# A change to a kernel

A Trainium2 kernel in raw Bass. Each change is traced through the code before it is run; then its result is given, and at the end why.

## The inputs

From the reference program:

~~~python
kernel_name = 'mk_decoder_preln_d2_seqx_r8_58d4a9'
~~~

The reference program's inputs, by name, type and shape:

~~~text
x: float32 [4, 512, 128]
ctx_1024: float32 [4, 32, 128]
fside_BxSxS2_0: float32 [4, 512, 32]
mask_Bx1xS2_ik0: int32 [4, 1, 32]
mask_BxSxS2_ik1: int32 [4, 512, 32]
L0_attn_w_qkv: float32 [128, 384]
L0_attn_wo: float32 [128, 128]
L0_attn_lambda_q1: float32 [8]
L0_attn_lambda_q2: float32 [8]
L0_attn_lambda_k1: float32 [8]
L0_attn_lambda_k2: float32 [8]
L0_attn_norm_w: float32 [16, 8]
L0_ffn_gate_w: float32 [8, 128]
L0_ffn_gate_up_proj: float32 [8, 128, 256]
L0_ffn_down_proj: float32 [8, 128, 128]
L1_attn_Wq: float32 [128, 1024]
L1_attn_Wk: float32 [128, 256]
L1_attn_Wv: float32 [128, 256]
L1_attn_Wo: float32 [1024, 128]
L1_xattn_wq_k: float32 [128, 128]
L1_xattn_wq_b: float32 [128]
L1_xattn_wk_k: float32 [128, 128]
L1_xattn_wk_b: float32 [128]
L1_xattn_wv_k: float32 [128, 128]
L1_xattn_wv_b: float32 [128]
L1_xattn_wo_k: float32 [128, 128]
L1_xattn_wo_b: float32 [128]
L1_ffn_wg_red: float32 [16, 128]
L1_ffn_wg: float32 [8, 16]
L1_ffn_w1: float32 [8, 128, 512]
L1_ffn_b1: float32 [8, 512]
L1_ffn_w2: float32 [8, 512, 128]
L1_ffn_b2: float32 [8, 128]
~~~

## The kernel

This version passes the check below. Parts that the changes do not touch are left out, as marked.

~~~python
from contextlib import ExitStack
import concourse.bass as bass
from concourse import mybir
F32 = mybir.dt.float32
BF16 = mybir.dt.bfloat16
I32 = mybir.dt.int32
ALU = mybir.AluOpType
ACT = mybir.ActivationFunctionType
AX_X = mybir.AxisListType.X
P = 128
B, S, D = 4, 512, 128
SB = S // P
# ... lines 13 to 23 left out
def wait(eng, sem, value):
    if isinstance(value, int) and value <= 0:
        return
    eng.wait_ge(sem, value)
def spread(ap, axis, n):
    ap = ap.unsqueeze(axis)
    shape = list(ap.shape)
    shape[axis] = n
    return ap.broadcast_to(shape)
class Scope:
# ... lines 34 to 40 left out
    def sb(self, name, shape, dt=F32):
        return self.ctx.enter_context(self.nc.sbuf_tensor(f"{self.prefix}_{name}", shape, dt))
    def ps(self, name, shape, dt=F32):
        return self.ctx.enter_context(self.nc.psum_tensor(f"{self.prefix}_{name}", shape, dt))
# ... lines 45 to 56 left out
class LayerNorm:
    EPS = 1e-5
    def __init__(self, sc, g, psum, rows=None, tag="ln"):
# ... lines 60 to 77 left out
    def gpsimd(self, pool, batches=range(B)):
        for b in batches:
            t = slice(SB * b, SB * b + SB)
# ... lines 81 to 98 left out
    def scalar(self, act, batches=range(B)):
        for b in batches:
            act.wait_ge(self.turned, b + 1)
            act.activation(self.g.XT[:, b * S:(b + 1) * S], self.psum[b % len(self.psum)][:, :], ACT.Copy
                           ).then_inc(self.xt, 1)
    def vector_copy(self, dve, b):
        dve.wait_ge(self.turned, b + 1)
        dve.tensor_copy(self.g.XT[:, b * S:(b + 1) * S], self.psum[b % len(self.psum)][:, :]).then_inc(self.xt, 1)
# ... lines 107 to 128 left out
def stage_project0(nc, g, dram, out):
    with ExitStack() as ctx:
        sc = Scope(nc, ctx, "p0")
        bank = [sc.ps(f"bank{i}", [P, 512]) for i in range(2)]
        ln = LayerNorm(sc, g, [sc.ps(f"ln{i}", [P, 512]) for i in range(2)])
# ... lines 134 to 147 left out
        def placements(n, which, part):
            buf = {"hi": hi, "mid": mid, "lo": lo}[part]
            tok, slots, col = {"q": (g.q_tok, Q_SLOTS, 0), "k": (g.k_tok, K_SLOTS, D)}[which]
            units = slice(QUADS * (n // SB), QUADS * (n // SB) + QUADS)
            dst = tok[:, units, n % SB, :].rearrange("p g (j s d) -> p g j s d", s=W0 // HALF, d=HALF)
            src = buf[:, n % 2, col:col + D].rearrange("p (g j d) -> p g j d", g=QUADS, d=HALF)
            return [(dst[:, :, :, s0:s0 + step * (count - 1) + 1:step, :], spread(src, 3, count))
# ... lines 155 to 159 left out
        def _(sp):
# ... lines 161 to 169 left out
            for n in ("wk", "wv", "wq", "wo"):
# ... lines 171 to 179 left out
        def _(pool):
# ... lines 181 to 186 left out
            pool.tensor_copy(g.ident16[:, :], g.ident[:, :]).then_inc(const, 1)
# ... lines 188 to 221 left out
        def _(pe):
# ... lines 223 to 225 left out
            for n in range(NT):
# ... lines 227 to 230 left out
                pe.matmul(bank[n % 2][:, 0:3 * D], g.XT[:, n * P:(n + 1) * P], wqkv[:, :],
# ... lines 232 to 263 left out
def stage_attention0(nc, g):
    with ExitStack() as ctx:
        sc = Scope(nc, ctx, "a0")
        rows = [sc.ps(f"rows{i}", [P, 2, S]) for i in range(2)]
        turned = [sc.ps(f"turned{i}", [P, S]) for i in range(3)]
        acc = sc.ps("acc", [P, S])
        rows16 = [r[:, 0, :].bitcast(BF16) for r in rows]
        turned16 = [t[:, :].bitcast(BF16) for t in turned]
        qk = [sc.sb(f"qk{i}", [P, 2, S], BF16) for i in range(3)]
        q2 = [sc.sb(f"q2{i}", [P, S], BF16) for i in range(2)]
        qs = [sc.sb(f"qs{i}", [P, SB, 4 * W0], BF16) for i in range(2)]
        probs = sc.sb("probs", [P, 8, S])
        HW = HD0 + 1
        vg = [sc.sb(f"vg{i}", [P, SB, 2, 32]) for i in range(2)]
        nmax = [sc.sb(f"nmax{i}", [P, SB, 4]) for i in range(2)]
        left = sc.sb("left", [P, SB, 4])
        none = sc.sb("none", [P, SB, 4])
        o_sb = sc.sb("o_sb", [P, S])
# ... lines 282 to 284 left out
        both = sc.sb("both", [P, 2, SB, 2, HD0])
# ... lines 286 to 300 left out
        diag = sc.sb("diag", [P, B, SB, D])
# ... lines 302 to 320 left out
        N = UNITS
        SIX = 6
        CHAIN = 9
        LOOPED = (4, N - 4)
        def run(eng, body):
            first, rounds = 7, (N - 1 - 7) // SIX
            for i in range(-1, first):
                body(i, 0)
            with eng.Fori(0, rounds) as r:
                for u in range(SIX):
                    body(first + u, r)
            for i in range(first + SIX * rounds, N + 3):
# ... lines 333 to 358 left out
        def _(sp):
# ... lines 360 to 368 left out
            for t in range(SB):
                sp.dma_start(diag[KEYS * t:KEYS * t + KEYS, :, t, :],
# ... lines 371 to 375 left out
        def _(pe):
# ... lines 377 to 387 left out
            def row_pair(at, what, i, r):
# ... lines 389 to 393 left out
                for jj in range(2):
                    j = (p % 2) * 2 + jj
                    q = slice(32 * j, 32 * j + 32)
# ... lines 397 to 399 left out
            def qk_turn(i, r):
                n = row_item(i, ("turn", 0))
                wait(pe, row_out, n - 1 + ROWS * r)
                for half, tok in enumerate((g.q_tok, g.k_tok)):
                    for t in range(SB):
                        last = pe.transpose(rows16[n % 2][:, half * S + t * P:half * S + (t + 1) * P],
                                            tok[:, i + 1 + SIX * r, t, :], g.ident16[:, :])
                last.then_inc(row_in, 1)
            def turn_tile(i, r, k):
# ... lines 409 to 413 left out
                q = slice(32 * j, 32 * j + 32)
# ... lines 415 to 424 left out
            def shift_turn(i, r):
# ... lines 426 to 428 left out
                for t in range(SB):
                    last = pe.transpose(turned16[n % 3][:, t * P:(t + 1) * P], qs[i % 2][:, t, :], g.ident16[:, :])
# ... lines 431 to 450 left out
            def logits_of(b):
                ln.ready(pe, b)
                for t in range(SB):
                    n = SB * b + t
                    last = pe.matmul(own[b][:, t * KEYS:(t + 1) * KEYS], g.XT[:, n * P:(n + 1) * P],
                                     g.ctx_t[:, KEYS * b:KEYS * b + KEYS], start=True, stop=True)
                last.then_inc(s_lg, 1)
            def cross_of(b):
# ... lines 459 to 466 left out
                pe.matmul(c_out[b % 2], cwt[:, b, :], diag[:, b].rearrange("p t d -> p (t d)"), start=True, stop=True
# ... lines 468 to 524 left out
        def _(dve):
# ... lines 526 to 528 left out
            dve.reduce_sum(lams[:, 0:2], lamp[:, :, :], AX_X).then_inc(lam, 1)
# ... lines 530 to 533 left out
            def pair_max(i, n, r, p):
                dve.wait_ge(row_in, n + 1 + ROWS * r)
                dve.tensor_reduce(nmax[i % 2][:, p // 2, (p % 2) * 2:(p % 2) * 2 + 2], rows[n % 2][:, :, :], AX_X,
# ... lines 537 to 559 left out
            def soften(b):
                dve.wait_ge(s_lg, b + 1)
                dve.wait_ge(s_bias, 1)
                dve.scalar_tensor_tensor(out=cw[:, b], in0=own[b][:, 0:SB * KEYS].rearrange("p (t k) -> p t k", k=KEYS),
                                         scalar=float(D) ** -0.5, in1=spread(bias[:, b, :], 1, SB), op0=ALU.mult,
                                         op1=ALU.add).then_inc(s_l1, 1)
                dve.wait_ge(s_l1, b + 1)
                dve.tensor_reduce(cmax[:, b, :], cw[:, b], AX_X, ALU.max, negate=True).then_inc(s_nm, 1)
                dve.wait_ge(s_nm, b + 1)
                dve.tensor_tensor(cw[:, b], cw[:, b], spread(cmax[:, b, :], 2, KEYS), ALU.add).then_inc(s_z, 1)
            def cross_sum(b):
                dve.wait_ge(s_e, b + 1)
                dve.reduce_sum(csum[:, b, :], cw[:, b], AX_X).then_inc(s_sum, 1)
# ... lines 573 to 594 left out
            def last_pair():
# ... lines 596 to 601 left out
                link(dve.tensor_tensor(o_n[:, :, :, :], o, spread(rsum[:, :, :], 3, HD0), ALU.mult))
# ... lines 603 to 606 left out
                link(dve.reduce_sum(ms[:, :], sq[:, :, :], AX_X))
# ... lines 608 to 610 left out
                link(dve.tensor_tensor(pairs, pairs, spread(rms[:, :], 2, HD0), ALU.mult))
                for u in range(2):
                    n = N - 2 + u
                    last = dve.tensor_tensor(cat[:, n // QUADS, :, n % QUADS, :].rearrange("p d (h t) -> p h t d", t=SB),
                                             both[:, :, :, u, :], spread(nw[:, n, :, :], 2, SB), ALU.mult)
# ... lines 616 to 640 left out
        def _(act):
            act.wait_ge(lam, 2)
            act.activation(lams[:, 2:4], lams[:, 0:2], ACT.Exp).then_inc(lam, 1)
# ... lines 644 to 646 left out
            def body(i, r):
                if has_out(i) and not has_turn(i):
                    copy_acc(i, r)
                for what, k in turn_items(i):
# ... lines 651 to 654 left out
                    if what == "exp":
# ... lines 656 to 658 left out
                        act.activation(probs[:, (tb % 2) * 4 + j, :], turned[n % 3][:, :], ACT.Exp,
# ... lines 660 to 665 left out
                    else:
                        act.activation(q2[i % 2][:, :], turned16[n % 3][:, 0:S], ACT.Copy).then_inc(turn_out, 1)
            run(act, body)
            def cross_exp(b):
                act.wait_ge(s_z, b + 1)
                act.activation(cw[:, b], cw[:, b], ACT.Exp).then_inc(s_e, 1)
# ... lines 672 to 687 left out
        def _(pool):
# ... lines 689 to 701 left out
            def body(i, r):
                if has_row(i):
# ... lines 704 to 715 left out
                    pool.tensor_tensor(v[:, :, :, SHIFT], nmax[u][:, :, :], none[:, :, :], ALU.add).then_inc(cut, 1)
                    pool.wait_ge(cut, base + 2)
                    pool.tensor_tensor(left[:, :, :], nmax[u][:, :, :], v[:, :, :, SHIFT],
# ... lines 719 to 724 left out
                if has_out(i) and i < N + 1:
# ... lines 726 to 733 left out
                    pool.tensor_tensor(o_n[:, :, :, :], o, spread(rsum[:, :, :], 3, HD0), ALU.mult).then_inc(used, 1)
# ... lines 735 to 738 left out
                if i == 1:
                    pool.memset(diag[:, :, :, :], 0.0).then_inc(zero, 1)
# ... lines 741 to 747 left out
                if has_norm(i) and i < N + 2:
# ... lines 749 to 764 left out
                    pool.tensor_tensor(pairs, pairs, spread(rms[:, :], 2, HD0), ALU.mult).then_inc(pc, 1)
                    pool.wait_ge(pc, base + 9)
                    pool.wait_ge(nws, 2)
                    for u in range(2):
                        n = 2 * m + u + SIX * r
                        dst = cat[:, n // QUADS, :, n % QUADS, :] if isinstance(n, int) else by_unit[:, n, :, :]
                        last = pool.tensor_tensor(dst.rearrange("p d (h t) -> p h t d", t=SB),
                                                  both[:, :, :, u, :], spread(nw[:, n, :, :], 2, SB), ALU.mult)
# ... lines 773 to 779 left out
class Router:
    def __init__(self, sc, g):
# ... lines 782 to 786 left out
        self.score = sc.sb("rt_score", [P, NT])
# ... lines 788 to 790 left out
    def scalar(self, act):
        act.wait_ge(self.shifted, 1)
        act.activation(self.p[:, :, :], self.p[:, :, :], ACT.Exp).then_inc(self.exp, 1)
    def softmax(self, dve, link, logits):
        dve.wait_ge(self.logit_s, 1)
        link(dve.tensor_reduce(self.v[:, :], logits, AX_X, ALU.max, negate=True))
        dve.tensor_tensor(self.p[:, :, :], logits, spread(self.v[:, :], 2, E), ALU.add).then_inc(self.shifted, 1)
        dve.wait_ge(self.exp, 1)
        link(dve.reduce_sum(self.v[:, :], self.p[:, :, :], AX_X))
        link(dve.reciprocal(self.v[:, :], self.v[:, :]))
        link(dve.tensor_tensor(self.p[:, :, :], self.p[:, :, :], spread(self.v[:, :], 2, E), ALU.mult))
    def first_largest(self, dve, link, p, score, pick):
        link(dve.tensor_reduce(score[:, :], p, AX_X, ALU.max))
        link(dve.tensor_tensor(self.t[:, :, :], p, spread(score[:, :], 2, E), ALU.is_equal))
        link(dve.tensor_tensor(self.t[:, :, :], self.t[:, :, :], spread(self.g.rank[:, :], 1, NT), ALU.mult))
        link(dve.tensor_reduce(self.v[:, :], self.t[:, :, :], AX_X, ALU.max))
        link(dve.tensor_tensor(pick[:, :, :], self.t[:, :, :], spread(self.v[:, :], 2, E), ALU.is_equal))
    def top2(self, dve, logits, eps):
        link = Chain(dve, self.chain)
        self.softmax(dve, link, logits)
        one, two = self.pick
        self.first_largest(dve, link, self.p[:, :, :], self.score, one)
        link(dve.scalar_tensor_tensor(out=two[:, :, :], in0=one[:, :, :], scalar=-2.0, in1=self.p[:, :, :],
                                      op0=ALU.mult, op1=ALU.add))
        self.first_largest(dve, link, two[:, :, :], self.score, two)
        link(dve.tensor_tensor(one[:, :, :], one[:, :, :], two[:, :, :], ALU.add))
        link(dve.tensor_tensor(self.p[:, :, :], self.p[:, :, :], one[:, :, :], ALU.mult))
        for last in (False, True):
            link(dve.reduce_sum(self.v[:, :], self.p[:, :, :], AX_X))
            link(dve.tensor_scalar(self.v[:, :], self.v[:, :], eps, None, ALU.add))
            link(dve.reciprocal(self.v[:, :], self.v[:, :]))
            if not last:
                link(dve.tensor_tensor(self.p[:, :, :], self.p[:, :, :], spread(self.v[:, :], 2, E), ALU.mult))
        dve.tensor_tensor(self.route[:, :, :].rearrange("p e n -> p n e"), self.p[:, :, :],
                          spread(self.v[:, :], 2, E), ALU.mult).then_inc(self.done, 1)
    def top1(self, dve, logits):
        link = Chain(dve, self.chain)
        self.softmax(dve, link, logits)
        self.first_largest(dve, link, self.p[:, :, :], self.score, self.pick[0])
        dve.tensor_tensor(self.route[:, :, :].rearrange("p e n -> p n e"), self.pick[0][:, :, :],
                          spread(self.score[:, :], 2, E), ALU.mult).then_inc(self.done, 1)
def stage_mixture0(nc, g):
    with ExitStack() as ctx:
        sc = Scope(nc, ctx, "m0")
        route_ps = sc.ps("route_logits", [P, 512])
        rt = Router(sc, g)
        gate = [sc.ps(f"gate{i}", [P, S]) for i in range(2)]
        up = [sc.ps(f"up{i}", [P, S]) for i in range(2)]
        down = [sc.ps(f"down{i}", [P, SB, D]) for i in range(2)]
        wgu, wdn, w_in = g.m0_wgu, g.m0_wdn, g.m0_in
        silu = [sc.sb(f"silu{i}", [P, S]) for i in range(2)]
        hid = [sc.sb(f"hid{i}", [P, S]) for i in range(2)]
# ... lines 843 to 852 left out
        def _(sp):
            def body(r, first):
                for u in range(2):
                    if first:
# ... lines 857 to 863 left out
        def _(pe):
            def route_logits():
                for n in range(NT):
                    last = pe.matmul(route_ps[:, n * E:(n + 1) * E], g.XT[:, n * P:(n + 1) * P], g.gwt[:, :],
# ... lines 868 to 877 left out
            def body(r, first):
                for u in range(2 * B):
# ... lines 880 to 885 left out
                    for half, dst in ((0, gate[k]), (1, up[k])):
                        last = pe.matmul(dst[:, :], wgu[u // B][:, half * D:(half + 1) * D],
                                         g.XT[:, b * S:(b + 1) * S], start=True, stop=True)
                    last.then_inc(s_gu, 1)
                    if first and u == 0:
                        route_logits()
                    else:
                        down_of(t - 1, (u - 1) % (2 * B))
            run(pe, body)
            down_of(T - 1, 2 * B - 1)
        @block.scalar
        def _(act):
            def body(r, first):
                for u in range(2 * B):
                    t = 2 * B * r + u
                    act.wait_ge(s_gu, t + 1)
                    wait(act, s_h, t - 1)
                    act.activation(silu[u % 2][:, :], gate[u % 2][:, :], ACT.Silu).then_inc(s_silu, 1)
                    if first and u == 0:
                        rt.scalar(act)
            run(act, body)
        @block.vector
        def _(dve):
            def add(t, e, u):
                dve.wait_ge(s_dn, t + 1)
                for i in range(SB):
                    n = SB * (u % B) + i
                    x = g.X[:, n, :]
                    last = dve.scalar_tensor_tensor(out=x, in0=down[u % 2][:, i, :], scalar=rt.route[:, e, n:n + 1],
                                                    in1=x, op0=ALU.mult, op1=ALU.add)
                last.then_inc(s_x, 1)
            def body(r, first):
                for u in range(2 * B):
                    t = 2 * B * r + u
                    dve.wait_ge(s_silu, t + 1)
                    wait(dve, s_dn, t - 1)
                    dve.tensor_tensor(hid[u % 2][:, :], silu[u % 2][:, :], up[u % 2][:, :],
                                      ALU.mult).then_inc(s_h, 1)
                    if first and u == 0:
                        rt.top2(dve, route_ps[:, 0:NT * E].rearrange("p (n e) -> p n e", e=E), 1e-9)
                        dve.wait_ge(rt.done, 1)
                    else:
                        add(t - 1, 2 * r + (u - 1) // B, (u - 1) % (2 * B))
            run(dve, body)
            add(T - 1, E - 1, 2 * B - 1)
        @block.gpsimd
        def _(pool):
            pool.memset(blank[:, :, :], 0.0).then_inc(blank_s, 1)
            pool.dma_start(g.m1_wgr[:, :], g.dram["L1_ffn_wg_red"]).then_inc(small_in, 16)
            pool.dma_start(g.m1_wg[:, :], g.dram["L1_ffn_wg"]).then_inc(small_in, 16)
            pool.dma_start(g.m1_b1r[:, :], g.dram["L1_ffn_b1"].rearrange("e (f p) -> (e f) p", p=P)
                           ).then_inc(small_in, 16)
            pool.dma_start(g.m1_b2[:, :, :].rearrange("p e d -> p (e d)"),
                           g.dram["L1_ffn_b2"].rearrange("e d -> (e d)").unsqueeze(0).broadcast_to([P, E * D])
                           ).then_inc(small_in, 16)
            pool.wait_ge(blank_s, 1)
            for k in range(SLOTS1 // BLANK):
                if k:
                    pool.wait_ge(blank_d, 16 * k)
                pool.iota(blank[:, :, D], pattern=[[1, BLANK // P]], base=NT * P + k * BLANK,
                          channel_multiplier=BLANK // P, allow_small_or_imprecise_dtypes=True).then_inc(blank_s, 1)
                pool.wait_ge(blank_s, k + 2)
                pool.dma_start(g.m1_xs_d[k * BLANK:(k + 1) * BLANK, :].rearrange("(p a) d -> p a d", p=P),
                               blank[:, :, :]).then_inc(blank_d, 16)
            pool.memset(g.m1_ones16[:, :], 1.0).then_inc(hm, 1)
            pool.wait_ge(hm, 1)
            pool.affine_select(out=g.m1_below[:, :], in_=g.m1_ones16[:, :], compare_op=ALU.is_ge, fill=0.0, base=-1,
                               pattern=[[1, P]], channel_multiplier=-1).then_inc(hm, 1)
            pool.iota(g.m1_nth[:, :], pattern=[[1, TILES1]], base=0, channel_multiplier=0,
                      allow_small_or_imprecise_dtypes=True).then_inc(hm, 1)
            pool.iota(g.m1_which[:, :], pattern=[[1, E]], base=0, channel_multiplier=0,
                      allow_small_or_imprecise_dtypes=True).then_inc(hm, 1)
            pool.iota(g.m1_cnt[:, :], pattern=[[REGION, E]], base=0, channel_multiplier=0,
                      allow_small_or_imprecise_dtypes=True).then_inc(hm, 1)
            pool.iota(g.m1_xe[:, :, D], pattern=[[P, NT]], base=0, channel_multiplier=1,
                      allow_small_or_imprecise_dtypes=True).then_inc(hm, 1)
            pool.wait_ge(small_in, 16 * 4)
            pool.wait_ge(hm, 6)
            pool.wait_ge(blank_d, 16 * (SLOTS1 // BLANK))
HQ, HKV, HD1 = 16, 4, 64
GROUP = HQ // HKV
UNITS1 = B * HKV
# ... lines 968 to 977 stand in the diff
        ln = LayerNorm(sc, g, turn)
        LAG, RING = 3, 4
        wv = sc.sb("wv", [P, HKV * HD1])
        wo = sc.sb("wo", [P, HQ // 2, D])
        wq = [sc.sb(f"wq{i}", [P, GROUP * HD1]) for i in range(2)]
        wk = [sc.sb(f"wk{i}", [P, 2, HD1]) for i in range(2)]
        vals = sc.sb("vals", [P, UNITS1, SB, HD1])
        v_s = [sc.sb(f"v_s{i}", [P, SB, HD1]) for i in range(2)]
        k_s = [sc.sb(f"k_s{i}", [P, S]) for i in range(2)]
        q_s = [[sc.sb(f"q_s{i}{j}", [P, S]) for j in range(PAIRS)] for i in range(2)]
        prob = [sc.sb(f"prob{i}", [P, 2, S]) for i in range(RING)]
        pt = [[sc.sb(f"pt{i}{j}", [P, SB, S]) for j in range(2)] for i in range(PAIRS)]
        ct = [sc.sb(f"ct{i}", [P, S]) for i in range(PAIRS)]
        nmax = sc.sb("nmax", [P, RING, 2])
        rsum = sc.sb("rsum", [P, RING, 2])
        rinv = sc.sb("rinv", [P, RING, 2])
        causal = sc.sb("causal", [P, P], BF16)
        w_q_in = [sc.sem(f"wq_in{i}") for i in range(2)]
        copied = [sc.sem(f"turn_copied{j}") for j in range(2)]
        (wv_in, wo_in, cz, v_mm, v_ev, vcp, pj, pje, s_s, mx, ex, ri, scl, tps, pvs, cte, ys, ye) = (
            sc.sem(n) for n in (
                "wv_in", "wo_in", "causal_ready", "v_projected", "v_copied", "v_placed", "projected", "proj_copied",
                "scores", "max", "exp", "recip", "divided", "turned", "pv", "context_copied", "y", "residual"))
        block = sc.block()
        N = UNITS1
        FIRST = 3
        ROUNDS = (N - 2 - FIRST) // 2
        def run(eng, body):
            for i in range(FIRST):
                body(i, 0)
            with eng.Fori(0, ROUNDS) as r:
                for u in range(2):
                    body(FIRST + u, r)
            for i in range(FIRST + 2 * ROUNDS, N + 1):
                body(i, 0)
# ... lines 1013 to 1018 stand in the diff
        def batch_of(i, r):
            return i // HKV if isinstance(r, int) else (i + 2 * r) // HKV
        @block.sync
        def _(sp):
            def load(i, r):
                h = (i + 2 * r) % HKV
                sp.dma_start(wq[i % 2][:, :], g.dram["L1_attn_Wq"].rearrange("d (h w) -> h d w", h=HKV)[h]).then_inc(
                    w_q_in[i % 2], 16)
                for j in range(2):
                    sp.dma_start(wk[i % 2][:, j, :], g.dram["L1_attn_Wk"].rearrange("d (h w) -> h d w", h=HKV)[h]
                                 ).then_inc(w_q_in[i % 2], 16)
            sp.dma_start(wv[:, :], g.dram["L1_attn_Wv"]).then_inc(wv_in, 16)
            load(0, 0)
            load(1, 0)
            sp.dma_start(wo[:, :, :], g.dram["L1_attn_Wo"].rearrange("(a w) d -> w a d", w=P)).then_inc(wo_in, 16)
            for e in range(0, E, 2):
                sp.dma_start(g.m1_w2[:, e:e + 2, :, :],
                             g.dram["L1_ffn_w2"][e:e + 2].rearrange("e (f p) d -> p e f d", p=P)).then_inc(g.m1_in, 16)
                sp.dma_start(g.m1_w1[:, e:e + 2, :], g.dram["L1_ffn_w1"][e:e + 2].rearrange("e d h -> d e h")
                             ).then_inc(g.m1_in, 16)
            def body(i, r):
                if i + 2 < N:
                    sp.wait_ge(pj, 3 * (i + 1) + 6 * r)
                    load(i + 2, r)
            run(sp, body)
        @block.gpsimd
        def _(pool):
            pool.memset(causal[:, :], 0.0).then_inc(cz, 1)
            pool.wait_ge(cz, 1)
            pool.affine_select(out=causal[:, :], in_=causal[:, :], compare_op=ALU.is_ge, fill=-1e30, base=0,
                               pattern=[[-1, P]], channel_multiplier=1).then_inc(cz, 1)
            ln.gpsimd(pool)
            pool.wait_ge(v_ev, NT)
            def body(i, r):
                if has_unit(i):
                    wait(pool, pvs, PAIRS * (i - 1) + 2 * PAIRS * r)
                    pool.tensor_copy(v_s[i % 2][:, :, :], vals[:, i + 2 * r, :, :]).then_inc(vcp, 1)
                    for it in range(ITEMS):
                        t, width = ITEMS * i + it, (BLOCKS[it % SB] + 1) * P
                        pr = prob[t % RING][:, :, 0:width]
                        pool.wait_ge(ri, t + 1 + 2 * ITEMS * r)
                        pool.tensor_tensor(pr, pr, spread(rinv[:, t % RING, :], 2, width), ALU.mult).then_inc(scl, 1)
            run(pool, body)
        @block.tensor
        def _(pe):
            ln.tensor(pe)
            pe.wait_ge(wv_in, 16)
# ... lines 1066 to 1072 stand in the diff
            def project(i, r, which):
                b = batch_of(i, r)
                if which == 0:
                    pe.wait_ge(w_q_in[i % 2], 48 * (i // 2 + 1) + 48 * r)
                w = (wk[i % 2][:, :, :].rearrange("p a d -> p (a d)") if which == 0 else
                     wq[i % 2][:, (which - 1) * P:which * P])
                x = g.XT[:, b * S:(b + 1) * S] if isinstance(b, int) else g.XT[:, bass.ds(b * S, S)]
                pe.matmul(misc[:, :], w, x, start=True, stop=True).then_inc(pj, 1)
# ... lines 1081 to 1096 stand in the diff
                pe.wait_ge(scl, t + 1 + 2 * ITEMS * r)
                for j in range(2):
                    wait(pe, copied[j], t + 2 * ITEMS * r)
                    for tb in range(sb + 1):
                        last = pe.transpose(turn[j][:, tb * P:(tb + 1) * P], prob[t % RING][:, j, tb * P:(tb + 1) * P],
                                            g.ident[:, :])
                    last.then_inc(tps, 1)
            def pv_of(i, r, p):
                q = PAIRS * i + p
                for j in range(2):
                    pe.wait_ge(copied[j], SB * (q + 1) + 2 * ITEMS * r)
                wait(pe, cte, q + 2 * PAIRS * r)
                pe.wait_ge(vcp, i + 1 + 2 * r)
                for tb in range(SB):
                    for j in range(2):
                        last = pe.matmul(acc[j * HD1:(j + 1) * HD1, tb * P:S], v_s[i % 2][:, tb, :],
                                         pt[p][j][:, tb, tb * P:S], start=(tb == 0), stop=(tb == SB - 1))
                last.then_inc(pvs, 1)
            def y_of(i, r):
                h = (i + 2 * r) % HKV
                pe.wait_ge(cte, PAIRS * (i + 1) + 2 * PAIRS * r)
                for sb in range(SB):
                    for p in range(PAIRS):
                        w = wo[:, PAIRS * h + p, :]
                        last = pe.matmul(misc[:, sb * P:(sb + 1) * P], ct[p][:, sb * P:(sb + 1) * P], w,
                                         start=(p == 0), stop=(p == PAIRS - 1))
                last.then_inc(ys, 1)
            project(0, 0, 0)
            pe.wait_ge(pje, 1)
            project(0, 0, 1)
            pe.wait_ge(wo_in, 16)
            def body(i, r):
                for it in range(ITEMS):
                    if has_unit(i):
                        scores_of(i, r, it)
                    back, it2 = unit_of(i, it - LAG)
                    if has_unit(back) and back >= 0:
                        turn_of(back, r, it2)
                    if it == 1 and has_unit(i):
                        pe.wait_ge(pje, 3 * i + 2 + 6 * r)
                        project(i, r, 2)
                    if it == 3 and has_last(i):
                        pv_of(i - 1, r, 1)
                    if it == 5 and has_last(i):
                        if has_unit(i):
                            pe.wait_ge(pje, 3 * (i + 1) + 6 * r)
                        y_of(i - 1, r)
                    if it == 6 and has_next(i):
                        if has_last(i):
                            pe.wait_ge(ye, i + 2 * r)
                        pe.wait_ge(pje, 3 * (i + 1) + 6 * r)
                        project(i + 1, r, 0)
                    if it == 7 and has_next(i):
                        pe.wait_ge(pje, 3 * (i + 1) + 1 + 6 * r)
                        project(i + 1, r, 1)
                    if it == 7 and has_unit(i):
                        pv_of(i, r, 0)
            run(pe, body)
        @block.scalar
        def _(act):
            ln.scalar(act)
# ... lines 1158 to 1164 stand in the diff
                if which == 0:
                    act.activation(k_s[i % 2][:, :], misc[:, :], ACT.Copy, scale=float(HD1) ** -0.5).then_inc(pje, 1)
                else:
                    act.activation(q_s[i % 2][which - 1][:, :], misc[:, :], ACT.Copy).then_inc(pje, 1)
            for which in range(2):
                copy_projection(0, 0, which)
            def exp_of(i, r, it):
                t, width = ITEMS * i + it, (BLOCKS[it % SB] + 1) * P
# ... lines 1173 to 1179 stand in the diff
                act.wait_ge(tps, 2 * t + j + 1 + 4 * ITEMS * r)
                wait(act, pvs, PAIRS * (i - 1) + p + 1 + 2 * PAIRS * r)
                act.activation(pt[p][j][:, 0:sb + 1, sb * P:(sb + 1) * P],
                               turn[j][:, 0:(sb + 1) * P].rearrange("p (a s) -> p a s", s=P),
                               ACT.Copy).then_inc(copied[j], 1)
            def copy_context(i, r, p):
                act.wait_ge(pvs, PAIRS * i + p + 1 + 2 * PAIRS * r)
                wait(act, ys, i + 2 * r)
                act.activation(ct[p][:, :], acc[:, :], ACT.Copy).then_inc(cte, 1)
            def body(i, r):
                for it in range(ITEMS):
                    back, it2 = unit_of(i, it - LAG)
                    if has_unit(back) and back >= 0:
                        for j in range(2):
                            if by_act(j, BLOCKS[it2 % SB]):
                                copy_turn(back, r, it2, j)
                    if has_unit(i):
                        exp_of(i, r, it)
                    if it == 1 and has_unit(i):
                        copy_projection(i, r, 2)
                    if it == 3 and has_last(i):
                        copy_context(i - 1, r, 1)
                    if it == 6 and has_next(i):
                        copy_projection(i + 1, r, 0)
                    if it == 7 and has_next(i):
                        copy_projection(i + 1, r, 1)
                    if it == 7 and has_unit(i):
                        copy_context(i, r, 0)
            run(act, body)
        @block.vector
        def _(dve):
            ln.vector_stats(dve)
            ln.vector_norm(dve)
# ... lines 1213 to 1219 stand in the diff
                dve.wait_ge(ex, 2 * (t + 1) + 4 * ITEMS * r)
                wait(dve, scl, t - RING + 1 + 2 * ITEMS * r)
                dve.reciprocal(rinv[:, t % RING, :], rsum[:, t % RING, :]).then_inc(ri, 1)
            def copy_turn(i, r, it, j):
                t, sb, p = ITEMS * i + it, BLOCKS[it % SB], it // SB
                dve.wait_ge(tps, 2 * t + j + 1 + 4 * ITEMS * r)
                wait(dve, pvs, PAIRS * (i - 1) + p + 1 + 2 * PAIRS * r)
                dve.tensor_copy(pt[p][j][:, 0:sb + 1, sb * P:(sb + 1) * P],
                                turn[j][:, 0:(sb + 1) * P].rearrange("p (a s) -> p a s", s=P)).then_inc(copied[j], 1)
            def body(i, r):
                for it in range(ITEMS):
                    if has_unit(i):
                        max_of(i, r, it)
                    back, it2 = unit_of(i, it - 1)
                    if has_unit(back) and back >= 0:
                        invert(back, r, it2)
                    back, it2 = unit_of(i, it - LAG)
                    if has_unit(back) and back >= 0:
                        for j in range(2):
                            if not by_act(j, BLOCKS[it2 % SB]):
                                copy_turn(back, r, it2, j)
                    if it == 5 and has_last(i):
                        b = batch_of(i - 1, r)
                        dve.wait_ge(ys, i + 2 * r)
                        x = (g.X[:, SB * b:SB * b + SB, :] if isinstance(b, int) else
                             g.X[:, bass.ds(b * SB, SB), :])
                        dve.tensor_tensor(x, x, misc[:, :].rearrange("p (t d) -> p t d", d=D), ALU.add
                                          ).then_inc(ye, 1)
            run(dve, body)
H2 = 16
HD2 = D // H2
HG = 4
G2 = H2 // HG
W2 = HG * HD2
C1_LOADS = 10
def stage_cross1_mixture1(nc, g, out):
    with ExitStack() as ctx:
        sc = Scope(nc, ctx, "c1")
        proj = sc.ps("proj", [P, S])
        tail = sc.ps("tail", [P, S])
        logits = [sc.ps(f"logits{i}", [P, H2, KEYS]) for i in range(3)]
        turn = [sc.ps(f"turn{i}", [P, G2, P]) for i in range(2)]
        o_ps = sc.ps("o", [P, SB, D])
        ln = LayerNorm(sc, g, [proj, proj])
        hmask = sc.sb("hmask", [P, H2])
        bias = sc.sb("bias", [P, NT, KEYS])
        ctx4 = sc.sb("ctx4", [P, B, 4, KEYS])
        kt = sc.sb("kt", [P, B, KEYS])
        kd = sc.sb("kd", [P, B, H2, KEYS])
        vd = sc.sb("vd", [P, B, G2, W2])
        qt = sc.sb("qt", [P, B, S])
        w = [sc.sb(f"w{i}", [P, H2, KEYS]) for i in range(3)]
        wg = [sc.sb(f"wg{i}", [P, H2, KEYS]) for i in range(2)]
        wt = [sc.sb(f"wt{i}", [P, G2, P]) for i in range(2)]
        nmax = sc.sb("nmax", [P, 3, H2])
        rsum = sc.sb("rsum", [P, 2, SB, H2])
        on = [sc.sb(f"on{i}", [P, SB, D]) for i in range(2)]
        ot = [sc.sb(f"ot{i}", [P, S]) for i in range(2)]
        (hm, vz, s_bias, c4, s_kt, s_ktc, s_kd, s_v, s_vd, s_q, s_qc, s_lg, s_l1, s_nm, s_z, s_e, s_sum,
         s_r, s_w, s_wt, s_wtc, s_o, s_on, s_ot, s_otc, s_y, s_x, s_xb) = (sc.sem(n) for n in (
            "head_mask", "v_zeroed", "bias", "ctx4", "k_projected", "k_copied", "k_placed",
            "v_projected", "v_placed", "q_projected", "q_copied", "logits", "biased", "max", "shifted", "exp", "sum",
            "recip", "gated", "w_turned", "w_copied", "out", "out_normed", "out_turned", "out_copied", "y",
            "residual", "bias_added"))
        xe, wg_n, cnt = g.m1_xe, g.m1_wg, g.m1_cnt
        ln2 = LayerNorm(sc, g, [proj], rows=xe, tag="lm")
        flat = [t[:, :, :].rearrange("p a b -> p (a b)") for t in (*logits, *turn, o_ps)]
        gate_ps = [flat[1], flat[2], flat[0]]
        rank_ps = [bank[:, P:2 * P].rearrange("p (n e) -> p n e", e=E) for bank in gate_ps]
        PASSES = [(0, 2 * SB), (2 * SB, 3 * SB), (3 * SB, NT)]
        up = [bank.rearrange("p (f q) -> p f q", q=P) for bank in flat[3:5]]
        xps = [flat[1], flat[2]]
        down = [tail[:, :], flat[5]]
        route_t, bias_ps = flat[5], [proj[:, :], flat[0]]
        wge = sc.sb("wge", [P, E])
        wsq = sc.sb("wsq", [E, GD])
        wnorm = sc.sb("wnorm", [E, 4])
        wgu = sc.sb("wgu", [E, GD])
        wgut = sc.sb("wgut", [GD, E])
        b1t = sc.sb("b1t", [P, E, FC])
        rp = sc.sb("rp", [P, NT, E])
        rv = sc.sb("rv", [P, NT])
        rtop = sc.sb("rtop", [P, NT, E])
        pick16 = sc.sb("pick16", [P, NT, E], BF16)
        rts = sc.sb("rts", [P, NT, E])
        rtt = sc.sb("rtt", [P, P])
        ones8 = sc.sb("ones8", [P, E])
        tiles_i = sc.sb("tiles_i", [P, E], I32)
        tiles = sc.sb("tiles", [P, E])
        tend = sc.sb("tend", [P, E])
        shift_e = sc.sb("shift_e", [P, E])
        place = sc.sb("place", [P, NT, E])
        pos = sc.sb("pos", [P, NT])
        pos_i = sc.sb("pos_i", [P, NT], I32)
# ... lines 1314 to 1317 left out
        row = sc.sb("row", [P, TILES1])
# ... lines 1319 to 1343 left out
        def width(p): return PASSES[p][1] - PASSES[p][0]
        def span(p): return slice(*PASSES[p])
# ... lines 1346 to 1350 left out
        def _(sp):
            sp.wait_ge(s_map, 2)
            sp.wait_ge(scat, 16 * NT)
            for t in range(T):
                first = sp.value_load(row_i[0:1, t:t + 1], min_val=0, max_val=SLOTS1 - P)
                sp.dma_start(xs[:, t, :], xs_d[bass.ds(first, P), :]).then_inc(xs_in[t], 16)
# ... lines 1357 to 1359 left out
        def _(pool):
# ... lines 1361 to 1371 left out
            for step in range(STEPS):
                s = step
                if has(s):
                    pool.wait_ge(s_nm, s + 1)
                    pool.tensor_tensor(w[s % 3][:, :, :], w[s % 3][:, :, :], spread(nmax[:, s % 3, :], 2, KEYS),
                                       ALU.add).then_inc(s_z, 1)
                s = step - 1
                if has(s):
                    pool.wait_ge(s_e, s + 1)
                    wait(pool, s_wt, s - 1)
                    pool.tensor_tensor(wg[s % 2][:, :, :], w[s % 3][:, :, :], spread(g.c1_gp[:, s, :], 1, H2),
# ... lines 1383 to 1385 left out
                if step % SB == 0 and 1 <= step // SB <= B:
# ... lines 1387 to 1389 left out
                    pool.tensor_tensor(x, x, spread(g.c1["bo"][:, :], 1, SB), ALU.add).then_inc(s_xb, 1)
# ... lines 1391 to 1415 left out
        def _(pe):
# ... lines 1417 to 1419 left out
            def project(b):
                ln.ready(pe, b)
                pe.matmul(proj[:, :], g.c1["wq"][:, :], g.XT[:, b * S:(b + 1) * S], start=True, stop=True).then_inc(s_q, 1)
# ... lines 1423 to 1430 left out
            def route_logits(p, batches):
                pe.wait_ge(s_l1, NT)
                for b in batches:
                    ln2.ready(pe, b)
                    for n in range(SB * b, SB * b + SB):
                        k = n - PASSES[p][0]
                        last = pe.matmul(gate_ps[p][:, k * E:(k + 1) * E], g.XT[:, n * P:(n + 1) * P], wge[:, :],
                                         start=True, stop=True)
                last.then_inc(r_logit, 1)
            def rank_of(p):
                pe.wait_ge(s_pick, p + 1)
                n0, w = PASSES[p][0], width(p)
                pe.matmul(rank_ps[p][:, 0:w, :], g.m1_below[:, :], pick16[:, span(p), :], start=True, stop=False,
                          skip_group_check=True)
                for k in range(w):
                    last = pe.matmul(rank_ps[p][:, k + 1:w + 1, :], g.m1_ones16[:, :], spread(pick16[:, n0 + k, :], 1, w - k),
                                     start=False, stop=(k == w - 1), skip_group_check=True)
# ... lines 1448 to 1452 left out
            for b in range(B):
                last = pe.matmul(o_ps[:, b, :], ctx4[:, b].rearrange("p a k -> p (a k)"), g.c1["wv"][:, :],
# ... lines 1455 to 1557 left out
        def _(act):
# ... lines 1559 to 1564 left out
            def exp_of(p):
                act.wait_ge(r_shift, p + 1)
                act.activation(rp[:, span(p), :], rp[:, span(p), :], ACT.Exp).then_inc(r_exp, 1)
# ... lines 1568 to 1574 left out
            for step in range(STEPS):
# ... lines 1576 to 1585 left out
                if has(s):
                    act.wait_ge(s_z, s + 1)
                    act.activation(w[s % 3][:, :, :], w[s % 3][:, :, :], ACT.Exp).then_inc(s_e, 1)
# ... lines 1589 to 1624 left out
        def _(dve):
            dve.memset(ones8[:, :], 1.0).then_inc(wnd, 1)
            dve.memset(wnorm[:, 1:2], 0.5).then_inc(wnd, 1)
            dve.tensor_copy(ctx4[:, :, :, :], spread(g.ctx_t[:, :].rearrange("p (b k) -> p b k", k=KEYS), 2, 4)
# ... lines 1629 to 1634 left out
            def place_keys(b):
                dve.tensor_tensor(kd[:, b, :, :], spread(kt[:, b, :], 1, H2), spread(hmask[:, :], 2, KEYS), ALU.mult
# ... lines 1637 to 1642 left out
            for q in range(HG):
                rows, cols = slice(KEYS * q, KEYS * q + KEYS), slice(q * HD2, (q + 1) * HD2)
                last = dve.tensor_tensor(vd[rows, :, :, cols], o_ps[rows, :, :].rearrange("p b (a w) -> p b a w", w=W2)[:, :, :, cols],
                                         spread(g.c1["bv"][rows, :].rearrange("p (a w) -> p a w", w=W2)[:, :, cols], 1, B),
# ... lines 1647 to 1649 left out
            def choose(p):
                dve.wait_ge(r_logit, p + 1)
                logit = gate_ps[p][:, 0:width(p) * E].rearrange("p (n e) -> p n e", e=E)
                link(dve.tensor_reduce(rv[:, span(p)], logit, AX_X, ALU.max, negate=True))
                dve.tensor_tensor(rp[:, span(p), :], logit, spread(rv[:, span(p)], 2, E), ALU.add).then_inc(r_shift, 1)
            def pick(p):
                n, q, top = span(p), rp[:, span(p), :], rtop[:, span(p), :]
                dve.wait_ge(r_exp, p + 1)
                link(dve.reduce_sum(rv[:, n], q, AX_X))
                link(dve.reciprocal(rv[:, n], rv[:, n]))
                link(dve.tensor_tensor(q, q, spread(rv[:, n], 2, E), ALU.mult))
                link(dve.tensor_reduce(xe[:, n, D + 1], q, AX_X, ALU.max))
                link(dve.tensor_tensor(top, q, spread(xe[:, n, D + 1], 2, E), ALU.is_equal))
                link(dve.tensor_tensor(top, top, spread(g.rank[:, :], 1, width(p)), ALU.mult))
                link(dve.tensor_reduce(rv[:, n], top, AX_X, ALU.max))
                dve.tensor_tensor(pick16[:, n, :], top, spread(rv[:, n], 2, E), ALU.is_equal).then_inc(s_pick, 1)
            def place_rows(p):
                n, w = span(p), width(p)
                dve.wait_ge(s_rank, p + 1)
                link(dve.tensor_tensor(place[:, n, :], rank_ps[p][:, 0:w, :], spread(cnt[:, :], 1, w), ALU.add))
                link(dve.tensor_tensor(place[:, n, :], place[:, n, :], pick16[:, n, :], ALU.mult))
                link(dve.reduce_sum(pos[:, n], place[:, n, :], AX_X))
# ... lines 1672 to 1674 left out
            for step in range(STEPS):
# ... lines 1676 to 1687 left out
                if has(s):
                    dve.wait_ge(s_lg, s + 1)
                    wait(dve, s_w, s - 2)
                    dve.tensor_tensor(w[s % 3][:, :, :], logits[s % 3][:, :, :], spread(bias[:, s, :], 1, H2),
                                      ALU.add).then_inc(s_l1, 1)
                    dve.wait_ge(s_l1, s + 1)
                    dve.tensor_reduce(nmax[:, s % 3, :], w[s % 3][:, :, :], AX_X, ALU.max, negate=True).then_inc(s_nm, 1)
                s = step - 1
                if has(s):
# ... lines 1697 to 1700 left out
                    dve.reduce_sum(rsum[:, b % 2, t, :], w[s % 3][:, :, :], AX_X).then_inc(s_sum, 1)
# ... lines 1702 to 1708 left out
                if closes(s):
# ... lines 1710 to 1715 left out
                    dve.tensor_tensor(on[b % 2][:, :, :].rearrange("p t (h d) -> p (t h) d", d=HD2),
                                      o_ps[:, :, :].rearrange("p t (h d) -> p (t h) d", d=HD2),
                                      spread(rsum[:, b % 2, :, :].rearrange("p t h -> p (t h)"), 2, HD2),
# ... lines 1719 to 1753 left out
            link(dve.tensor_tensor(past[:, :, :], spread(tend[:, :], 1, T), spread(g.m1_nth[:, :], 2, E), ALU.is_le))
            link(dve.reduce_sum(eid[:, :], past[:, :, :], AX_X))
            link(dve.tensor_scalar(eid[:, :], eid[:, :], float(E - 1), None, ALU.min))
            dve.tensor_copy(eid_i[:, :], eid[:, :]).then_inc(s_map, 1)
            link(dve.tensor_tensor(past[:, :, :], spread(g.m1_which[:, :], 1, T), spread(eid[:, :], 2, E), ALU.is_equal))
# ... lines 1759 to 1761 left out
            link(dve.tensor_tensor(moved[:, :, :], past[:, :, :], spread(shift_e[:, :], 1, T), ALU.mult))
            link(dve.reduce_sum(row[:, :], moved[:, :, :], AX_X))
# ... lines 1764 to 1767 left out
            for f in range(FC):
                last = dve.tensor_tensor(b1w[:, :, f, :], past[:, :, :], spread(b1t[:, :, f], 1, T), ALU.mult)
            last.then_inc(s_b1, 1)
            dve.wait_ge(s_b1, 1)
            dve.reduce_sum(b1s[:, :, :], b1w[:, :, :, :], AX_X).then_inc(s_b1, 1)
# ... lines 1773 to 1810 left out
def decoder(nc, dram, out, stages=6):
    with ExitStack() as ctx:
        sc = Scope(nc, ctx, "g")
# ... lines 1814 to 1817 left out
        g.XT = sc.sb("XT", [P, B * S])
        g.ident = sc.sb("ident", [P, P])
        g.ident16 = sc.sb("ident16", [P, P], BF16)
# ... lines 1821 to 1831 left out
        g.c1 = {n: sc.sb("c1_" + n, [P, D]) for n in ("wk", "wv", "wq", "wo", "bv", "bo")}
# ... lines 1833 to 1863 left out
def kernel(**inputs):
# ... lines 1865 to 1873 left out
    out = nc.dram_tensor("out", (B, S, D), F32, kind="ExternalOutput").ap()
# ... lines 1875 to 1877 left out
~~~

## The check

Each version is built for the chip and then run in the instruction-level simulator with its race detector on. The run must end, and the outputs must be finite and agree with the reference within bounds. A version can fail by a data race, a semaphore race, a deadlock, NaN or inf, wrong values, a read of memory that it has not written, or a refusal by the build. The simulator fills memory that was never written with NaN and refuses most reads of bytes that still belong to an earlier tile.

## Change 1, to the kernel above

~~~diff
--- before.py
+++ after.py
@@ -968,10 +968,12 @@
 PAIRS = GROUP // 2
 ITEMS = PAIRS * SB
 BLOCKS = (0, 1, 2, 3)
+FIRST_BANK = (0, 1, 2, 0, 2, 3, 0, 2)
+HELD_BY = (2, 3, 3, 2, 2, 3, 3, 2)
 def stage_attention1(nc, g):
     with ExitStack() as ctx:
         sc = Scope(nc, ctx, "a1")
-        score = [sc.ps(f"score{i}", [P, 2, S]) for i in range(2)]
+        score = sc.ps("score", [P, 4, S])
         turn = [sc.ps(f"turn{i}", [P, S]) for i in range(2)]
         acc = sc.ps("acc", [P, S])
         misc = sc.ps("misc", [P, S])
@@ -1013,6 +1015,11 @@
         def has_unit(i): return i < N
         def has_next(i): return i + 1 < N
         def has_last(i): return i >= 1
+        def heads(it):
+            k, wide = FIRST_BANK[it], (BLOCKS[it % SB] + 1) * P
+            if BLOCKS[it % SB] < 2:
+                return score[:, k, :].rearrange("p (j s) -> p j s", j=2)[:, :, 0:wide]
+            return score[:, k:k + 2, 0:wide]
         def by_act(j, sb): return (j, sb) in ((0, 3),)
         def unit_of(i, it):
             return (i, it) if it >= 0 else (i - 1, it + ITEMS)
@@ -1066,7 +1073,7 @@
             for n in range(NT):
                 ln.ready(pe, n // SB)
                 wait(pe, v_ev, n - 3)
-                pe.matmul(score[n // 2 % 2][:, n % 2, 0:HKV * HD1], g.XT[:, n * P:(n + 1) * P], wv[:, :],
+                pe.matmul(score[:, n % 4, 0:HKV * HD1], g.XT[:, n * P:(n + 1) * P], wv[:, :],
                           start=True, stop=True).then_inc(v_mm, 1)
             pe.wait_ge(v_ev, NT)
             pe.wait_ge(cz, 2)
@@ -1081,16 +1088,21 @@
             def scores_of(i, r, it):
                 t, sb, p = ITEMS * i + it, BLOCKS[it % SB], it // SB
                 width = (sb + 1) * P
-                wait(pe, ex, 2 * (t - 1) + 4 * ITEMS * r)
+                wait(pe, ex, 2 * (t - HELD_BY[it] + 1) + 4 * ITEMS * r)
+                diag = slice(sb * P, width)
+                if sb < 2:
+                    pe.matmul(heads(it)[:, :, diag], g.ident16[:, :], spread(causal[:, :], 1, 2), start=True, stop=False,
+                              skip_group_check=True)
+                else:
+                    for j in range(2):
+                        pe.matmul(heads(it)[:, j, diag], g.ident16[:, :], causal[:, :], start=True, stop=False,
+                                  skip_group_check=True)
                 if it % SB == 0:
                     pe.wait_ge(pje, 3 * i + 2 + p + 6 * r)
                 for j in range(2):
                     h = slice(HD1 * j, HD1 * j + HD1)
-                    pe.matmul(score[t % 2][:, j, 0:width], q_s[i % 2][p][h, sb * P:(sb + 1) * P],
-                              k_s[i % 2][h, 0:width], start=True, stop=False)
-                for j in range(2):
-                    last = pe.matmul(score[t % 2][:, j, sb * P:width], g.ident16[:, :], causal[:, :],
-                                     start=False, stop=True)
+                    last = pe.matmul(heads(it)[:, j, :], q_s[i % 2][p][h, sb * P:(sb + 1) * P],
+                                     k_s[i % 2][h, 0:width], start=False, stop=True, skip_group_check=True)
                 last.then_inc(s_s, 1)
             def turn_of(i, r, it):
                 t, sb = ITEMS * i + it, BLOCKS[it % SB]
@@ -1158,7 +1170,7 @@
             for n in range(NT):
                 act.wait_ge(v_mm, n + 1)
                 act.activation(vals[:, HKV * (n // SB):HKV * (n // SB) + HKV, n % SB, :],
-                               score[n // 2 % 2][:, n % 2, 0:HKV * HD1].rearrange("p (h d) -> p h d", h=HKV),
+                               score[:, n % 4, 0:HKV * HD1].rearrange("p (h d) -> p h d", h=HKV),
                                ACT.Copy).then_inc(v_ev, 1)
             def copy_projection(i, r, which):
                 act.wait_ge(pj, 3 * i + which + 1 + 6 * r)
@@ -1173,7 +1185,7 @@
                 act.wait_ge(mx, t + 1 + 2 * ITEMS * r)
                 wait(act, tps, 2 * (t - RING + 1) + 4 * ITEMS * r)
                 for j in range(2):
-                    act.activation(prob[t % RING][:, j, 0:width], score[t % 2][:, j, 0:width], ACT.Exp,
+                    act.activation(prob[t % RING][:, j, 0:width], heads(it)[:, j, :], ACT.Exp,
                                    bias=nmax[:, t % RING, j:j + 1], accum_out=rsum[:, t % RING, j:j + 1]).then_inc(ex, 1)
             def copy_turn(i, r, it, j):
                 t, sb, p = ITEMS * i + it, BLOCKS[it % SB], it // SB
@@ -1213,7 +1225,7 @@
             def max_of(i, r, it):
                 t, width = ITEMS * i + it, (BLOCKS[it % SB] + 1) * P
                 dve.wait_ge(s_s, t + 1 + 2 * ITEMS * r)
-                dve.tensor_reduce(nmax[:, t % RING, :], score[t % 2][:, :, 0:width], AX_X, ALU.max,
+                dve.tensor_reduce(nmax[:, t % RING, :], heads(it), AX_X, ALU.max,
                                   negate=True).then_inc(mx, 1)
             def invert(i, r, it):
                 t = ITEMS * i + it
~~~

### Trace

1. Hunks in order.
- Constants `FIRST_BANK`, `HELD_BY`: tables indexed by item `it` 0..7.
- `score`: two [P,2,S] PSUM tensors become one [P,4,S], banks 0..3.
- `heads(it)`: for blocks 0 and 1 both heads share bank k, 256 columns each; for blocks 2 and 3 they take banks k, k+1.
- V projection writes `score[:, n % 4, ...]`.
- `scores_of`: new wait value on `ex`; mask matmuls move first with `start=True`; QK matmuls follow with `start=False`; `skip_group_check=True`.
- V copy on ACT reads `score[:, n % 4, ...]`.
- `exp_of` and `max_of` read `heads(it)`.

2. Constants. GROUP=4, PAIRS=2, SB=4, ITEMS=8, N=16. PSUM holds score 4 + turn 2 + acc 1 + misc 1 = 8 banks of 2 KiB, equal to the old total.

3. V projection. The old index `[n//2%2][n%2]` is linear bank n%4, as is the new one. Matmul n waits `v_ev >= n-3`, so copy n-4, the last reader of that bank, is done. `pe.wait_ge(v_ev, NT)` precedes every score matmul.

4. Banks per item, with sb = it%4:
- it0: bank 0, head columns 0:128 and 256:384
- it1: bank 1, 0:256 and 256:512
- it2: banks 2,3, width 384
- it3: banks 0,1, width 512
- it4: bank 2; it5: bank 3
- it6: banks 0,1; it7: banks 2,3

The largest slice is `2:4`, and the widest packed head is 256 columns, so every access is in bounds.

5. Does the `ex` wait free each bank before it is rewritten? `ex` gains 2 per item, so `2*(t-H+1)` means both exps of item t-H have finished. The last user of each item's banks:
- it0 bank 0: it6 of the previous unit, distance 2, H=2
- it1 bank 1: previous it6, distance 3, H=3
- it2 banks 2,3: previous it7, distance 3, H=3
- it3 banks 0,1: it0 and it1, nearest distance 2, H=2
- it4 bank 2: it2, distance 2, H=2
- it5 bank 3: it2, distance 3, H=3
- it6 banks 0,1: it3, distance 3, H=3
- it7 banks 2,3: it4 and it5, nearest distance 2, H=2

First trips: t=0 gives -2, t=1 gives -2, t=2 gives 0, all skipped by `wait`; t=2 follows only the V copies. t=3 waits 4 (items 0,1). Middle: i=3, r=2, it1: t=25, value 46+64=110, real item 57, item 54 (it6) done. Last: t=127 waits 252, item 125 done. DVE's read of item t-H is covered as well, since `act.wait_ge(mx, t + 1 ...)` stands before that item's exps. All eight entries match.

6. Do the looser waits release anything else? With H=3 the matmuls of item t run beside the exps of t-2 and t-1. For it1 (bank 1) those are it7 (2,3) and it0 (0); it2 (2,3) meets it0, it1; it5 (3) meets it3 (0,1), it4 (2); it6 (0,1) meets it4, it5. No overlap. `nmax` slot t%4 is written after `s_s` t, which implies exp t-3 and therefore t-4, the slot's last reader. No wait value rose, and the `pje` wait moved only past the mask matmuls, which read `ident16` and `causal` (ready by `pe.wait_ge(cz, 2)`). No new cycle arises.

7. Written bits. The Trainium skill, "PSUM — Partial Sum Buffer", states that a first matmul clears the bits of its whole bank on the quadrants written, and later matmuls add where a bit is set and overwrite where clear. For it3, the mask matmul clears bank 0 and sets 384:512; QK then overwrites 0:384 and adds on 384:512. For it1, one mask matmul writes 128:256 and 384:512 of bank 1 (256 columns, `spread` gives [P,2,128]); head 0 overwrites 0:128 and adds on the diagonal, head 1 likewise in 256:512. A single `start=True` per bank means neither head erases the other's bits. For it0 the QK adds onto the mask everywhere. Every column that DVE and ACT read is written in the same item; the values are mask plus QK as before.

8. Operands. The moving operand `spread(causal[:, :], 1, 2)` is bf16 in SBUF with partitions from dim 0 and a step of 0 in a later dim; both inputs are bf16 and the output is fp32 within one bank. Whether the builder checks a two-run output pattern, the Trainium skill does not say.

9. Neighbours on TensorE: do the two QK matmuls collide? `h = slice(HD1 * j, HD1 * j + HD1)` puts the operands of j=0 on partitions 0:64 and those of j=1 on 64:128, so K=64. The Trainium skill, "TensorE: Matmul & The Clock Gate", states that the row of the tile position follows the operands' start partition, and that matmuls on different row groups run concurrently, starting a few nanoseconds apart; program order of starts and ends does not keep them apart in time. These two are different row tiles. In the old code they wrote `score[t % 2][:, j, ...]`, one bank per j. Now, for sb<2, `heads(it)[:, 0, :]` and `heads(it)[:, 1, :]` lie in the same bank, and both have M=128, so they cover all four quadrants. The loop
`last = pe.matmul(heads(it)[:, j, :], ..., start=False, stop=True, skip_group_check=True)`
has no increment after j=0 and no wait before j=1; `last.then_inc(s_s, 1)` comes after both. The Trainium skill, "PSUM — Partial Sum Buffer", warns that two TensorE writes from different row tiles of one tiling mode into one bank and quadrant collide, disjoint columns being no protection, and that software must synchronise them. The first instance is i=0, it=0: columns 0:128 and 256:384 of bank 0. It recurs at it1, it4, it5 of every unit, 64 times in all. For sb>=2 the heads keep separate banks. This suspicion does not close: a bank conflict with nothing ordering it.

10. Readers in a packed bank. DVE's reduce precedes both exps through `mx`, and the two exps are on one engine, so no second engine shares the bank then. `skip_group_check` concerns accumulation groups by its name and adds no ordering.

11. Weighing. Bank reuse, bounds, written bits and waits all close on printed lines. The one open fault is step 9: the pair of K=64 matmuls on row tiles 0 and 64 writes one PSUM bank unsynchronised, on every schedule, first at the very first score item. A refusal of the mask matmul's pattern would come earlier but nothing printed supports it. The forecast is failure as a data race, a PSUM bank conflict in `scores_of`.

Verdict before the run: it fails with a data race (chance of passing: 36 in 100).

### Result

The version failed with a data race.

~~~text
PsumBankConflict: PSUM bank conflict (core 0): PE WRITE(a1_score) and the earlier PE WRITE(a1_score) both use PSUM bank 0, partitions 0-31, and nothing orders them: the earlier instruction is PE instruction #2337 and engine PE is only synchronized with PE instructions through #2335. PSUM collision: two Tensor Engine matmuls from different row tiles (stationary operands at SBUF partitions 0 and 64, tiling mode 64x128) write the same PSUM bank quadrant (partitions 0-127 and 0-127) without ordering. The PE array runs different row tiles of one tiling mode concurrently; on trn2 this is NRT error 1004 (PSUM_COLLISION) at 4 or more fp32 columns per matmul and silently wrong sums at 1-2 columns.
Prior Instruction I-6218 :  PE Matmult wait:S[a1_proj_copied]>=2 out=[dt.float32@a1_score_set:[[2048, 128], [1, 128]]] in=[dt.float32@a1_k_s0_set:[[512, 64], [1, 128]], dt.float32@a1_q_s00_set:[[512, 64], [1, 128]]] start_tensor_calc=False stop_tensor_calc=True tile_size=(64, 128) tile_position=(0, 0) 
Current Instruction I-6219 :  PE Matmult out=[dt.float32@a1_score_set+256:[[2048, 128], [1, 128]]] in=[dt.float32@a1_k_s0_set+32768:[[512, 64], [1, 128]], dt.float32@a1_q_s00_set+32768:[[512, 64], [1, 128]]] start_tensor_calc=False stop_tensor_calc=True tile_size=(64, 128) tile_position=(64, 0)  update:S[a1_scores]++1
~~~

## Trying a fix

Step 9 found this fault. I-6218 is its j=0 QK matmul at tile_position=(0, 0), I-6219 the j=1 one at (64, 0) and `a1_score_set+256`, both in bank 0. Only the second updates `a1_scores`. Needed: a completion wait between the two whenever `sb < 2`, which keeps the packed layout.

~~~diff
--- before.py
+++ after.py
@@ -997,4 +997,5 @@
         w_q_in = [sc.sem(f"wq_in{i}") for i in range(2)]
         copied = [sc.sem(f"turn_copied{j}") for j in range(2)]
+        s_half = sc.sem("half_scores")
         (wv_in, wo_in, cz, v_mm, v_ev, vcp, pj, pje, s_s, mx, ex, ri, scl, tps, pvs, cte, ys, ye) = (
             sc.sem(n) for n in (
@@ -1104,4 +1105,7 @@
                     last = pe.matmul(heads(it)[:, j, :], q_s[i % 2][p][h, sb * P:(sb + 1) * P],
                                      k_s[i % 2][h, 0:width], start=False, stop=True, skip_group_check=True)
+                    if sb < 2 and j == 0:
+                        last.then_inc(s_half, 1)
+                        pe.wait_ge(s_half, 4 * i + 2 * p + sb + 1 + 8 * r)
                 last.then_inc(s_s, 1)
             def turn_of(i, r, it):
~~~

The j=1 matmul now starts only after j=0 has completed. The new count gains 4 per unit, in the order it0, it1, it4, it5, hence `4 * i + 2 * p + sb + 1`, and 8 per round of two units. The first unit after the loop, i=13, waits for 53 after 52 earlier increments. Risks are one more semaphore and a fault hidden behind the first, perhaps in the written bits; bank reuse recounts clean, so a pass is likely. Chance of passing: 85 in 100.

The patched version passed the check.

The run confirms that a completion wait between the two QK matmuls of a packed bank ends the conflict, and the outputs agree with the reference; the patched version was not run on a chip. The patch cures the fault and keeps the packed layout. It gives up the overlap of the two row tiles for `sb < 2`. Another way is to give each head its own bank in `heads(it)`, but `FIRST_BANK`, `HELD_BY` and the mask matmuls would then have to be worked out again, and the packing would be gone.

## Why change 1 failed

The deciding rule is the one that step 9 takes from the Trainium skill's PSUM page: different row tiles of one tiling mode must not write one bank and quadrant unsynchronised. A chip would be harmed, since 128 columns per matmul lies in the range that raises error 1004. The original kernel has the same unwaited pair, protected by `score[t % 2][:, j, 0:width]`: with shape [P, 2, S], each head has its own 512-column bank.

The trace in hindsight. Step 9 decided the case and holds: it named the right cause and the right first instance. Its 64 occurrences recount as 4·16. The waits of step 5 also recount: -2, -2, 0, 4, then 46+64=110 and 252.

The failing run settles step 8's doubt, since the build accepted the two-run mask output. Step 10 read `skip_group_check` by its name alone; the conflict was reported with it set, so it did not hide this conflict.

That run stopped at the first score item. The patched version then ran to the end and passed with the same `FIRST_BANK`, `HELD_BY` and mask-first order, which supports the bank reuse of steps 5 and 6 and the values of step 7. No second fault showed.

To carry over. When a change packs several matmul outputs into one PSUM bank, check the start partition of each matmul's operands: matmuls of one tiling mode on different row tiles that write the same quadrant need separate banks, or a wait for the earlier one's completion or an explicit drain between them, even on disjoint columns.
